# A change to a kernel

A Trainium2 kernel in raw Bass. Each change is traced through the code before it is run; then its result is given, and at the end why.

## The inputs

The reference program's inputs, by name, type and shape:

~~~text
x: float32 [50000, 96]
src: int32 [50000]
dst: int32 [50000]
edge_attr_4: float32 [50000, 4]
L1_gnn_W_node: float32 [96, 96]
L1_gnn_b_node: float32 [96]
L1_gnn_g_node: float32 [96]
L1_gnn_beta_node: float32 [96]
L1_gnn_W_edge: float32 [4, 96]
L1_gnn_b_edge: float32 [96]
L1_gnn_g_edge: float32 [96]
L1_gnn_beta_edge: float32 [96]
L1_gnn_W_msg: float32 [288, 96]
L1_gnn_b_msg: float32 [96]
L1_gnn_g_msg: float32 [96]
L1_gnn_beta_msg: float32 [96]
~~~

## The kernel

This version passes the check below. Parts that the changes do not touch are left out, as marked.

~~~python
import concourse.bass as bass
from concourse import mybir
from contextlib import ExitStack
F32 = mybir.dt.float32
I32 = mybir.dt.int32
ALU = mybir.AluOpType
ACT = mybir.ActivationFunctionType
AXX = mybir.AxisListType.X
P = 128
N = 50000
E = 50000
C = 96
ED = 4
EPS = 1e-5
W = 4
NODE_GROUPS = 98
NWIN = W * NODE_GROUPS
NPAD = NWIN * P
FULL_WIN = N // P
REST = N - FULL_WIN * P
T = 8
EDGE_GROUPS = 50
EPAD = EDGE_GROUPS * T * P
PAD_DST = NPAD
DUMP = NPAD + 1
TABLE_ROWS = NPAD + 1 + P
R = 15
ROW_GROUPS = FULL_WIN // R
CHUNK = E // (2 * EDGE_GROUPS)
NCHUNK = 2 * EDGE_GROUPS
SLOTS = 2
WP_E = 96
ROW = C + 2
HI, LO = 13, 32
A1 = C + 1
NACC = 2
# ... lines 37 to 43 left out
def wait(engine, sem, value):
    if not (isinstance(value, int) and value <= 0):
        engine.wait_ge(sem, value)
def is_last(i, n):
    return isinstance(i, int) and i == n - 1
def program(nc, x, src_g, dst_g, dst_row, dst_line, ea_t, ea_g, valid, w_node, b_node, g_node, beta_node, w_edge, b_edge,
            g_edge, beta_edge, w_msg, b_msg, g_msg, beta_msg, out):
    h1_tab = nc.dram_tensor("h1_tab", [N, C], F32, kind="Internal").ap()
    p_tab = nc.dram_tensor("p_tab", [NPAD, C], F32, kind="Internal").ap()
    q_tab = nc.dram_tensor("q_tab", [NPAD + 1, C], F32, kind="Internal").ap()
    sums = [nc.dram_tensor(f"sums{a}", [TABLE_ROWS, A1], F32, kind="Internal").ap() for a in range(NACC)]
    edge_rows = nc.dram_tensor("edge_rows", [EPAD, ROW], F32, kind="Internal").ap()
    src_p = nc.dram_tensor("src_p", [P, EDGE_GROUPS * T], I32, kind="Internal").ap()
    dst_q = nc.dram_tensor("dst_q", [P, EDGE_GROUPS * T], I32, kind="Internal").ap()
    msgs = [nc.dram_tensor(f"msgs{a}", [TABLE_ROWS, C], F32, kind="Internal").ap() for a in range(NACC)]
    whole = ExitStack()
    with whole:
        def keep(name, shape, dt=F32):
            return whole.enter_context(nc.sbuf_tensor(name, shape, dt))
        x1 = keep("x1", [P, NWIN * C])
        ident = keep("ident", [P, P])
        ones = keep("ones", [P, P])
        earlier = keep("earlier", [P, P])
        eps = keep("eps", [P, 1])
        dump_row = keep("dump_row", [P, 1])
        w_cat = keep("w_cat", [A1, 3 * C])
# ... lines 70 to 74 left out
        rows4 = keep("rows4", [P, 4 * C])
        kept = keep("kept", [P, NODE_GROUPS, 3 * W])
        grams = keep("grams", [C, 2, A1])
        starts = keep("starts", [1, 416], I32)
        flag = keep("flag", [1, 1], I32)
        line = keep("line", [P, P])
        v = Shared()
        v.edge_rows, v.src_p, v.dst_q, v.dst_line = edge_rows, src_p, dst_q, dst_line
        v.starts, v.flag, v.line, v.ea_g = starts, flag, line, ea_g
        v.x, v.src_g, v.dst_g, v.dst_row = x, src_g, dst_g, dst_row
        v.ea_t, v.valid, v.w_node, v.b_node = ea_t, valid, w_node, b_node
        v.g_node, v.beta_node, v.w_edge, v.b_edge = g_node, beta_node, w_edge, b_edge
        v.g_edge, v.beta_edge, v.w_msg, v.b_msg = g_edge, beta_edge, w_msg, b_msg
        v.g_msg, v.beta_msg, v.out, v.h1_tab = g_msg, beta_msg, out, h1_tab
        v.p_tab, v.q_tab, v.sums, v.msgs = p_tab, q_tab, sums, msgs
        v.x1, v.ident, v.ones, v.earlier = x1, ident, ones, earlier
        v.eps, v.dump_row, v.w_cat, v.w_ef = eps, dump_row, w_cat, w_ef
        v.w_e, v.be, v.ge, v.bte = w_e, be, ge, bte
        v.gn, v.btn, v.gm, v.btm = gn, btn, gm, btm
# ... lines 94 to 101 stand in the diff
    edges(nc, v, second=True)
    norm_rows_phase(nc, v)
    nodes(nc, v, last=True)
def setup_phase(nc, v):
    H = 2
    STEPS = ROW_GROUPS // H
    span = R * C
    main = FULL_WIN * P
    with ExitStack() as st:
        def sb(name, shape, dt=F32):
            return st.enter_context(nc.sbuf_tensor(name, shape, dt))
        def sem(name):
# ... lines 114 to 120 stand in the diff
        ids, consts = sem("ids"), sem("consts")
        weights, weights2 = sem("weights"), sem("weights2")
        x_in = [sem(f"x_in{u}") for u in range(H)]
        h_out = [sem(f"h_out{u}") for u in range(H)]
# ... lines 125 to 131 stand in the diff
        steps = STEPS
        with nc.Block() as block:
            @block.sync
            def _(sp):
                for dst, s in ((v.w_cat[0:C, 0:C], v.w_msg[0:C, :]), (v.w_cat[0:C, C:2 * C], v.w_msg[C:2 * C, :]),
                               (v.w_cat[0:C, 2 * C:], v.w_node[:, :]), (v.w_ef[:, :], v.w_msg[2 * C:3 * C, :]),
                               (v.w_e[:, :], v.w_edge[:, :]), (v.w_cat[C:A1, 2 * C:], v.b_node.rearrange("(a n) -> a n", a=1)),
                               (v.be, v.b_edge.rearrange("(n a) -> n a", a=1)), (v.ge, v.g_edge.rearrange("(n a) -> n a", a=1)),
                               (v.bte, v.beta_edge.rearrange("(n a) -> n a", a=1)), (v.gn, v.g_node.rearrange("(n a) -> n a", a=1)),
# ... lines 141 to 143 left out
                    sp.dma_start(dst, s).then_inc(weights, 16)
                def step(i):
                    for u in range(H):
                        g = H * i + u
                        wait(sp, x_free, g - H + 1)
                        sp.dma_start(xin[:, u, :], xv[:, bass.ds(g * span, span)]).then_inc(x_in[u], 16)
                loop(sp, steps, step)
                sp.wait_ge(x_free, ROW_GROUPS)
                sp.dma_start(xin[0:REST, 0, 0:C], v.x[main:N, :]).then_inc(rest_in, 16)
            @block.gpsimd
            def _(pool):
                pool.memset(v.ident[:, :], 0.0).then_inc(ids, 1)
# ... lines 156 to 185 stand in the diff
                    last = dve.bn_stats(bn[0:rows, u, r, :], xi[0:rows, r * C:(r + 1) * C])
                last.then_inc(chain, 1)
                m = [mom[0:rows, k, 0:nrow] for k in range(8)]
                me, se, mo, so = (bn[0:rows, u, 0:nrow, k] for k in (1, 2, 4, 5))
                wait(dve, chain, 5 * g + 1)
                dve.tensor_tensor(m[0], me, mo, ALU.add)
                dve.tensor_tensor(m[1], me, mo, ALU.subtract)
                dve.tensor_tensor(m[2], se, so, ALU.add).then_inc(chain, 1)
                wait(dve, chain, 5 * g + 2)
                dve.scalar_tensor_tensor(m[3], m[1], 0.25, m[1], ALU.mult, ALU.mult).then_inc(chain, 1)
                wait(dve, chain, 5 * g + 3)
                dve.scalar_tensor_tensor(m[4], m[2], 1.0 / C, m[3], ALU.mult, ALU.add).then_inc(var_ready, 1)
                wait(dve, std_ready, g + 1)
                dve.reciprocal(m[6], m[5]).then_inc(chain, 1)
                wait(dve, chain, 5 * g + 4)
                dve.scalar_tensor_tensor(m[7], m[0], -0.5, m[6], ALU.mult, ALU.mult).then_inc(chain, 1)
                wait(dve, chain, 5 * g + 5)
                wait(dve, h_out[u], 16 * stores)
                for r in range(nrow):
                    last = dve.tensor_scalar(xo[0:rows, r * C:(r + 1) * C], xi[0:rows, r * C:(r + 1) * C],
                                             m[6][:, r:r + 1], m[7][:, r:r + 1], ALU.mult, ALU.add)
                last.then_inc(x_free, 1)
            @block.vector
            def _(dve):
                dve.memset(v.w_cat[C:A1, 0:C], 0.0).then_inc(pads, 1)
                dve.memset(pad_row, -1e30).then_inc(pads, 1)
                def step(i):
                    for u in range(H):
                        norm(dve, P, R, xin[:, u, :], xout[:, u, :], u, H * i + u, x_in[u], 16 * (i + 1), i)
                loop(dve, steps, step)
                norm(dve, REST, 1, xin[:, 0, :], xout[:, 0, :], 0, ROW_GROUPS, rest_in, 16, STEPS)
            @block.scalar
            def _(act):
# ... lines 219 to 225 stand in the diff
                                   bias=v.eps[0:rows, :]).then_inc(std_ready, 1)
                def step(i):
                    for u in range(H):
                        g = H * i + u
                        root(P, R, g)
                        wait(act, x_free, g + 1)
                        act.activation(xout[:, u, :], xout[:, u, :], ACT.Relu).then_inc(h_ready, 1)
                        wait(act, h_ready, g + 1)
                        act.dma_start(hv[:, bass.ds(g * span, span)], xout[:, u, :]).then_inc(h_out[u], 16)
                loop(act, steps, step)
                root(REST, 1, ROW_GROUPS)
                act.wait_ge(x_free, ROW_GROUPS + 1)
                act.activation(xout[0:REST, 0, 0:C], xout[0:REST, 0, 0:C], ACT.Relu).then_inc(h_ready, 1)
                act.wait_ge(h_ready, ROW_GROUPS + 1)
                act.dma_start(v.h1_tab[main:N, :], xout[0:REST, 0, 0:C]).then_inc(rest_out, 16)
# ... lines 241 to 246 stand in the diff
        def sem(name):
            return st.enter_context(nc.semaphore(name + "p"))
        def part(dt, lo, n, rows=P):
            t = v.x1[0:rows, lo:lo + n]
            return t if dt == F32 else t.bitcast(dt)
        dg, sg, da, db = (part(I32, k * NT, NT) for k in range(4))
        hi, lo, t0, t1, t2, t3 = (part(I32, (4 + k) * NT, NT) for k in range(6))
        hif, lof, up = (part(F32, (10 + k) * NT, NT) for k in range(3))
# ... lines 255 to 257 left out
        base = 14 * NT + NT * (HI + LO) // 2
# ... lines 259 to 261 left out
        cnt, incl, one, sc = part(F32, o, 416, 1), part(F32, o + 416, 416, 1), part(F32, o + 832, 416, 1), part(F32, o + 1248, 8, 1)
# ... lines 263 to 265 left out
        loaded, chain, hot, crossed, moved, summed, stored = (sem(n) for n in ("loaded", "chain", "hot", "crossed", "moved", "summed", "stored"))
        with nc.Block() as block:
            @block.sync
            def _(sp):
                sp.dma_start(dg, v.dst_g).then_inc(loaded, 16)
                sp.dma_start(sg, v.src_g).then_inc(loaded, 16)
                sp.dma_start(da, v.dst_line[:, 0:EPAD].rearrange("a (p c) -> (a p) c", p=P)).then_inc(loaded, 16)
                sp.dma_start(db, v.dst_line[:, 1:EPAD + 1].rearrange("a (p c) -> (a p) c", p=P)).then_inc(loaded, 16)
                sp.wait_ge(crossed, 1)
                for k in range(T):
                    sp.dma_start(blocks[:, k * HI * LO:(k + 1) * HI * LO],
                                 cross[k * HI:(k + 1) * HI, k * LO:(k + 1) * LO]).then_inc(moved, 16)
                sp.wait_ge(stored, 32)
            @block.scalar
            def _(act):
                act.wait_ge(chain, 12)
                act.dma_start(v.src_p, t0).then_inc(stored, 16)
                act.dma_start(v.dst_q, t3).then_inc(stored, 16)
                act.wait_ge(stored, 32)
            @block.vector
            def _(dve):
# ... lines 287 to 328 left out
            def _(pe):
                pe.wait_ge(hot, 1)
                def step(i):
                    m = pe.matmul(ps[0:T * HI, 0:T * LO], oh_hi[:, bass.ds(i * T * HI, T * HI)],
                                  oh_lo[:, bass.ds(i * T * LO, T * LO)], start=isinstance(i, int) and i == 0,
                                  stop=is_last(i, EDGE_GROUPS), skip_group_check=True)
                    if is_last(i, EDGE_GROUPS):
                        m.then_inc(summed, 1)
                loop(pe, EDGE_GROUPS, step)
                pe.wait_ge(hot, 2)
                pe.matmul(ps1[0:1, 0:1], ups, v.ones[:, 0:1], start=True, stop=True).then_inc(summed, 1)
class EdgeStats:
    def __init__(self, nc, v, st, at):
        def sem(name):
            return st.enter_context(nc.semaphore(name + "e"))
# ... lines 344 to 399 left out
class Messages:
    def __init__(self, nc, v, st, got, gotq, msg, gathered, msg_free):
        def sb(name, shape):
            return st.enter_context(nc.sbuf_tensor(name + "m", shape, F32))
        def sem(name):
            return st.enter_context(nc.semaphore(name + "m"))
        def bank(name, n=1):
            return st.enter_context(nc.psum_tensor(name + "m", [P, n * 512], F32))
        self.v, self.got, self.gotq, self.msg, self.gathered = v, got, gotq, msg, gathered
# ... lines 409 to 411 left out
        self.ps_ef, self.ps_msg, self.ps_gram = bank("ps_ef", self.HB), bank("ps_msg", self.HB), bank("ps_gram")
        self.ea_in, self.ef_mm, self.ef_relu, self.msg_mm, self.with_p, self.with_q, self.ready, self.gram_done, self.ones, self.out = (
            sem(n) for n in ("ea_in", "ef_mm", "ef_relu", "msg_mm", "with_p", "with_q", "ready", "gram_done", "ones", "out"))
# ... lines 415 to 433 left out
    def gram(self, pe, i, u, k):
        first = isinstance(i, int) and i == 0 and u == 0 and k == 0
        end = is_last(i, EDGE_GROUPS // 2) and u == 1 and k == T - 1
        m = pe.matmul(self.ps_gram[0:C, 0:A1], self.msg(u, k, 0, C), self.msg(u, k, 0, A1), start=first, stop=end,
                      skip_group_check=True)
        if k == T - 1:
            m.then_inc(self.gram_done, 1)
    def edge_relu(self, act, g):
        HB = self.HB
        for h in range(HB):
            wait(act, self.ef_mm, HB * g + h + 1)
            wait(act, self.msg_mm, HB * (g - 1) + h + 1)
            act.activation(self.ef[:, h * 512:h * 512 + 512], self.ps_ef[0:C, h * 512:h * 512 + 512], ACT.Relu,
                           bias=self.v.be).then_inc(self.ef_relu, 1)
# ... lines 448 to 457 left out
    def message_relu(self, act, g, u):
        for h in range(self.HB):
            wait(act, self.with_q, self.HB * g + h + 1)
            self.msg_free(act, g)
            act.activation(self.msg(u, slice(4 * h, 4 * h + 4), 0, C), self.got[:, u, 4 * h:4 * h + 4, 0:C],
                           ACT.Relu).then_inc(self.ready, 1)
    def finish_dve(self, dve):
        dve.wait_ge(self.gram_done, EDGE_GROUPS)
        dve.tensor_copy(self.v.grams[:, 1, :], self.ps_gram[0:C, 0:A1]).then_inc(self.out, 1)
        dve.wait_ge(self.out, 1)
def gather_phase(nc, v, second):
    H = 2
    STEPS = EDGE_GROUPS // H
    tag = "g2" if second else "g1"
    with ExitStack() as st:
        def sb(name, shape, dt=F32):
            return st.enter_context(nc.sbuf_tensor(name + tag, shape, dt))
        def sem(name):
            return st.enter_context(nc.semaphore(name + tag))
        idx = [sb("src", [P, H, T], I32), sb("row", [P, H, T], I32)]
        dst = sb("dst", [P, H, T], I32)
        got = sb("got", [P, H, T, C if second else ROW])
        gotq = sb("gotq", [P, H, T, C]) if second else None
        rows = sb("rows", [P, H, T, ROW]) if second else got
        idx_in = [sem(f"idx_in{u}") for u in range(H)]
        gathered = [sem(f"gathered{u}") for u in range(H)]
        stored = [sem(f"stored{u}") for u in range(H)]
        dst_set, turn, ready = sem("dst_set"), sem("turn"), sem("ready")
        tables = [v.p_tab, v.q_tab] if second else [v.h1_tab]
        indices = [v.src_p, v.dst_q] if second else [v.src_g]
        NI = len(tables)
        def msg(u, k, c0, c1):
            return rows[:, u, k, c0:c1]
        if second:
            m = Messages(nc, v, st, got, gotq, msg, gathered, lambda act, g: wait(act, m.gram_done, g - 1))
        else:
            es = EdgeStats(nc, v, st, 0)
        with nc.Block() as block:
# ... lines 496 to 504 stand in the diff
                    if second:
                        m.load(sp, g)
# ... lines 507 to 519 stand in the diff
                    loads(i, 1)
                    store(i, 0)
                    if not is_last(i, STEPS):
                        loads(i + 1, 0)
                    store(i, 1)
                loop(sp, STEPS, step)
                if not second:
                    es.finish_sp(sp)
                for u in range(H):
                    sp.wait_ge(stored[u], 16 * STEPS)
            @block.gpsimd
            def _(pool):
                def step(i):
                    for u in range(H):
                        wait(pool, idx_in[u], 16 * (NI + 1) * (i + 1))
                        if second:
                            wait(pool, m.ready, m.HB * (2 * i + u - 1))
                        else:
                            wait(pool, stored[u], 16 * i)
# ... lines 539 to 546 left out
            def _(dve):
                for u in range(H):
                    dve.memset(rows[:, u, :, C:A1], 1.0).then_inc(ready, 1)
                def step(i):
                    for u in range(H):
                        wait(dve, idx_in[u], 16 * (NI + 1) * (i + 1))
                        wait(dve, stored[u], 16 * i)
                        dve.tensor_copy(rows[:, u, :, A1], dst[:, u, :]).then_inc(dst_set, 1)
                        if second:
                            m.add_parts(dve, i, u)
                        else:
                            es.take(dve, i, u)
# ... lines 559 to 561 left out
            def _(pe):
                pe.wait_ge(ready, H)
                def step(i):
# ... lines 565 to 580 left out
                def step(i):
                    for u in range(H):
                        if second:
                            m.edge_relu(act, 2 * i + u)
                            wait(act, stored[u], 16 * i)
                            m.message_relu(act, 2 * i + u, u)
                        else:
                            es.relus(act, i, u)
# ... lines 589 to 592 left out
    H = 2
    STEPS = EDGE_GROUPS // H
# ... lines 595 to 599 left out
        def sb(name, shape, dt=F32):
            return st.enter_context(nc.sbuf_tensor(name + tag, shape, dt))
        def sem(name):
            return st.enter_context(nc.semaphore(name + tag))
        def bank(name, n=1):
            return st.enter_context(nc.psum_tensor(name + tag, [P, n * 512], F32))
        src, dst, rows = (sb(n, [P, H, T], I32) for n in ("src", "dst", "rows"))
# ... lines 607 to 615 left out
            tot = sb("tot", [P, H, T, C])
# ... lines 617 to 628 left out
        gathered = [sem(f"gathered{u}") for u in range(H)]
        added = [sem(f"added{a}") for a in range(NACC)]
        floats, marked, differ, masked, rows_ready = (sem(n) for n in ("floats", "marked", "differ", "masked", "rows_ready"))
        totals, copied, turn, ready = (sem(n) for n in ("totals", "copied", "turn", "ready"))
# ... lines 633 to 688 left out
                def step(i):
                    gather(i, 1)
                    scatter(i, 0)
                    if not is_last(i, STEPS):
                        gather(i + 1, 0)
                    scatter(i, 1)
# ... lines 695 to 775 left out
                def step(i):
                    for u in range(H):
                        if second:
                            m.edge_relu(act, H * i + u)
                            m.message_relu(act, H * i + u, u)
                        else:
                            es.relus(act, i, u)
# ... lines 783 to 785 left out
def scattered_node_phase(nc, v, last):
    H = 2
    STEPS = NODE_GROUPS // H
# ... lines 789 to 791 left out
    WP = W * P
    with ExitStack() as st:
        def sb(name, shape, dt=F32):
            return st.enter_context(nc.sbuf_tensor(name + tag, shape, dt))
        def sem(name):
            return st.enter_context(nc.semaphore(name + tag))
        def bank(name, n=1):
            return st.enter_context(nc.psum_tensor(name + tag, [P, n * 512], F32))
        xs = sb("xs", [P, H, W, C])
        sa, sb_ = sb("sa", [P, H, W, width]), sb("sb", [P, H, W, width])
        xn = sb("xn", [P, H, W, C])
        ht = sb("ht", [A1, H, WP])
        ps_t, ps_o = bank("ps_t", H), bank("ps_o", H if last else W)
        mine = sb("mine", [P, H, 3 * W])
        y = sb("y", [P, H, W, C if last else A1])
        if last:
            fin = sb("fin", [P, H, W, C])
        else:
            pq = sb("pq", [P, H, W, 2 * C])
            bn, mom = sb("bn", [P, H, W, 6]), sb("mom", [P, H, 8, W])
# ... lines 812 to 817 left out
        stored = [sem(f"stored{u}") for u in range(H)]
        xw = v.x[0:FULL_WIN * P, :].rearrange("(w p) f -> p w f", p=P)
# ... lines 820 to 824 left out
        with nc.Block() as block:
# ... lines 826 to 946 left out
            def _(pe):
                if not last:
                    pe.wait_ge(ready, H)
                def step(i):
                    for u in range(H):
# ... lines 952 to 965 left out
                        else:
# ... lines 967 to 972 left out
                            for w in range(W):
                                first = isinstance(i, int) and i == 0 and u == 0 and w == 0
                                end = is_last(i, STEPS) and u == H - 1 and w == W - 1
                                m = pe.matmul(ps_gram[0:C, 0:A1], y[:, u, w, 0:C], y[:, u, w, :], start=first, stop=end,
                                              skip_group_check=True)
# ... lines 978 to 980 left out
            def _(act):
                def step(i):
                    for u in range(H):
# ... lines 984 to 991 left out
                        if last:
# ... lines 993 to 996 left out
                            if is_last(i, STEPS) and u == H - 1:
                                k = FULL_WIN - W * g
                                act.dma_start(v.out[W * g * P:FULL_WIN * P, :].rearrange("(w p) f -> p w f", p=P),
                                              fin[:, u, 0:k, :]).then_inc(stored[u], 16)
                                act.dma_start(v.out[FULL_WIN * P:N, :], fin[0:REST, u, k, :]).then_inc(stored[u], 16)
                            else:
                                act.dma_start(v.out[bass.ds(g * WP, WP), :].rearrange("(w p) f -> p w f", p=P),
                                              fin[:, u, :, :]).then_inc(stored[u], 16)
                        else:
                            o = ps_o[:, :].rearrange("p (w c) -> p w c", w=W)
                            wait(act, stored[u], 32 * i)
                            act.activation(pq[:, u, :, :], o[:, :, 0:2 * C], ACT.Copy).then_inc(pq_ready, 1)
                            wait(act, gram_done, g - 1)
                            act.activation(y[:, u, :, 0:C], o[:, :, 2 * C:3 * C], ACT.Relu).then_inc(y_ready, 1)
                            wait(act, pq_ready, g + 1)
                            for t, part in ((v.p_tab, pq[:, u, :, 0:C]), (v.q_tab, pq[:, u, :, C:2 * C])):
                                act.dma_start(t[bass.ds(g * WP, WP), :].rearrange("(p w) f -> p w f", w=W), part
                                              ).then_inc(stored[u], 16)
# ... lines 1015 to 1020 stand in the diff
        scrap = st.enter_context(nc.sbuf_tensor("scrap_n", [C, C], F32))
        ps = st.enter_context(nc.psum_tensor("ps_rows", [P, 512], F32))
        chain, std_ready, diag_ready, rows_mm = (st.enter_context(nc.semaphore(n)) for n in ("chain_n", "std_n", "diag_n", "rows_n"))
        s = v.small
        with nc.Block() as block:
            @block.vector
            def _(dve):
                n = [0]
                def link(ins):
# ... lines 1030 to 1051 left out
            def _(act):
                for l in range(2):
                    act.wait_ge(chain, 8 * l + 4)
                    act.activation(s[:, 9 * l + 4:9 * l + 5], s[:, 9 * l + 3:9 * l + 4], ACT.Sqrt, bias=v.eps[0:C, :]).then_inc(std_ready, 1)
            @block.tensor
            def _(pe):
                pe.wait_ge(diag_ready, 4)
                pe.matmul(ps[:, 0:4 * C], v.ones[0:C, :], diag[:, :, :].rearrange("p k c -> p (k c)"),
                          start=True, stop=True).then_inc(rows_mm, 1)
_OUT = ((N, C), "float32")
def kernel(x, src, dst, edge_attr_4, L1_gnn_W_node, L1_gnn_b_node, L1_gnn_g_node, L1_gnn_beta_node, L1_gnn_W_edge,
# ... lines 1063 to 1066 left out
    def padded(a, fill):
# ... lines 1068 to 1070 left out
    valid = np.zeros((1, NPAD), np.float32)
# ... lines 1072 to 1091 left out
~~~

## The check

Each version is built for the chip and then run in the instruction-level simulator with its race detector on. The run must end, and the outputs must be finite and agree with the reference within bounds. A version can fail by a data race, a semaphore race, a deadlock, NaN or inf, wrong values, a read of memory that it has not written, or a refusal by the build. The simulator fills memory that was never written with NaN and refuses most reads of bytes that still belong to an earlier tile. The race detector takes semaphore waits and drains, with what follows from them, as order. Queue order serves between TensorE's matmuls and transposes, except in the row-tile case below; on another engine it does not order a compute instruction's write after an earlier compute instruction's read, whatever the distance. It also counts as data races, when nothing orders them, two engines on one PSUM bank and 32-partition quadrant, reads included; two matmuls from different row tiles of one tiling mode into one bank and quadrant; and two Pool instructions in which different Q7 cores both read or both write the same 16 partitions, the cores being counted from each operand's start partition. A wait on an engine's compute instruction covers its earlier compute instructions. Most reads of SBUF or PSUM bytes last written under another tensor's name are refused, padding included.

## Change 1, to the kernel above

~~~diff
--- before.py
+++ after.py
@@ -94,8 +94,10 @@
         v.small, v.rows4, v.kept, v.grams = small, rows4, kept, grams
         setup_phase(nc, v)
         plan_phase(nc, v)
-        layers(nc, v, fast=False)
+        layers(nc, v, fast=True)
 def layers(nc, v, fast):
+    if not fast:
+        zero_phase(nc, v)
     edges, nodes = (gather_phase, sorted_node_phase) if fast else (scatter_phase, scattered_node_phase)
     edges(nc, v, second=False)
     nodes(nc, v, last=False)
@@ -114,7 +116,6 @@
             return st.enter_context(nc.semaphore(name))
         xin = v.x1[:, 0:H * span].rearrange("p (u c) -> p u c", u=H)
         xout = v.x1[:, H * span:2 * H * span].rearrange("p (u c) -> p u c", u=H)
-        zero = v.x1[:, 2 * H * span:2 * H * span + 32 * A1]
         pad_row = v.x1[0:1, 17000:17000 + C]
         bn = sb("bn", [P, H, R, 6])
         mom = sb("mom", [P, 8, R])
@@ -125,7 +126,7 @@
         chain, var_ready, std_ready, xn_ready, h_ready = (sem(n) for n in ("chain", "var_ready", "std_ready", "xn_ready", "h_ready"))
         x_free = sem("x_free")
         pads = sem("pads")
-        zeroed = sem("zeroed")
+        padded = sem("padded")
         rest_in, rest_out = sem("rest_in"), sem("rest_out")
         xv = v.x[0:main, :].rearrange("(p t) f -> p (t f)", p=P)
         hv = v.h1_tab[0:main, :].rearrange("(p t) f -> p (t f)", p=P)
@@ -156,30 +157,19 @@
                 pool.memset(v.earlier[:, :], 1.0).then_inc(ids, 1)
                 pool.memset(v.ones[:, :], 1.0).then_inc(ids, 1)
                 pool.memset(v.eps[:, :], EPS).then_inc(ids, 1)
-                pool.memset(zero, 0.0).then_inc(ids, 1)
                 pool.iota(v.dump_row[:, :], [[0, 1]], base=DUMP, channel_multiplier=1,
                           allow_small_or_imprecise_dtypes=True).then_inc(ids, 1)
                 pool.iota(v.line[:, :], [[1, P]], base=0, channel_multiplier=0,
                           allow_small_or_imprecise_dtypes=True).then_inc(ids, 1)
-                pool.wait_ge(ids, 7)
+                pool.wait_ge(ids, 6)
                 pool.affine_select(out=v.ident[:, :], in_=v.ident[:, :], compare_op=ALU.not_equal, fill=1.0,
                                    base=0, pattern=[[-1, P]], channel_multiplier=1).then_inc(consts, 1)
                 pool.affine_select(out=v.earlier[:, :], in_=v.earlier[:, :], compare_op=ALU.is_gt, fill=0.0,
                                    base=0, pattern=[[-1, P]], channel_multiplier=1).then_inc(consts, 1)
                 pool.wait_ge(consts, 2)
-                n_zero = 0
-                for tab, wdt in [(s, A1) for s in v.sums] + [(m, C) for m in v.msgs]:
-                    rows = TABLE_ROWS // P
-                    for r0 in range(0, rows, 32):
-                        r1 = min(r0 + 32, rows)
-                        pool.dma_start(tab[r0 * P:r1 * P, :].rearrange("(p r) f -> p (r f)", p=P),
-                                       zero[:, 0:(r1 - r0) * wdt]).then_inc(zeroed, 16)
-                        n_zero += 1
-                    pool.dma_start(tab[rows * P:TABLE_ROWS, :], zero[0:TABLE_ROWS - rows * P, 0:wdt]).then_inc(zeroed, 16)
-                    n_zero += 1
                 pool.wait_ge(pads, 2)
-                pool.dma_start(v.q_tab[PAD_DST:PAD_DST + 1, :], pad_row).then_inc(zeroed, 16)
-                pool.wait_ge(zeroed, 16 * (n_zero + 1))
+                pool.dma_start(v.q_tab[PAD_DST:PAD_DST + 1, :], pad_row).then_inc(padded, 16)
+                pool.wait_ge(padded, 16)
             def norm(dve, rows, nrow, xi, xo, u, g, loaded, loads, stores):
                 wait(dve, loaded, loads)
                 for r in range(nrow):
@@ -219,7 +209,7 @@
                 act.dma_start(v.rows4[0:1, C:2 * C], v.b_msg.rearrange("(a n) -> a n", a=1)).then_inc(weights2, 16)
                 act.wait_ge(weights, 16 * 14)
                 act.wait_ge(weights2, 16)
-                act.wait_ge(ids, 7)
+                act.wait_ge(ids, 6)
                 def root(rows, nrow, g):
                     wait(act, var_ready, g + 1)
                     act.activation(mom[0:rows, 5, 0:nrow], mom[0:rows, 4, 0:nrow], ACT.Sqrt,
@@ -241,6 +231,28 @@
                 for u in range(H):
                     act.wait_ge(h_out[u], 16 * steps)
                 act.wait_ge(rest_out, 16)
+def zero_phase(nc, v):
+    BR = 32
+    rows = TABLE_ROWS // P
+    zero = v.x1[:, 0:BR * A1]
+    with nc.semaphore("blank") as blank, nc.semaphore("zeroed") as zeroed:
+        with nc.Block() as block:
+            @block.vector
+            def _(dve):
+                dve.memset(zero, 0.0).then_inc(blank, 1)
+            @block.sync
+            def _(sp):
+                sp.wait_ge(blank, 1)
+                n = 0
+                for tab, wdt in [(s, A1) for s in v.sums] + [(m, C) for m in v.msgs]:
+                    for r0 in range(0, rows, BR):
+                        r1 = min(r0 + BR, rows)
+                        sp.dma_start(tab[r0 * P:r1 * P, :].rearrange("(p r) f -> p (r f)", p=P),
+                                     zero[:, 0:(r1 - r0) * wdt]).then_inc(zeroed, 16)
+                        n += 1
+                    sp.dma_start(tab[rows * P:TABLE_ROWS, :], zero[0:TABLE_ROWS - rows * P, 0:wdt]).then_inc(zeroed, 16)
+                    n += 1
+                sp.wait_ge(zeroed, 16 * n)
 def plan_phase(nc, v):
     NT = EDGE_GROUPS * T
     with ExitStack() as st:
@@ -496,9 +508,10 @@
             @block.sync
             def _(sp):
                 def loads(i, u):
-                    wait(sp, gathered[u], 16 * NI * T * i)
-                    wait(sp, dst_set, 2 * i + u - 1)
-                    g = 2 * i + u
+                    g = H * i + u
+                    read, copied = 16 * NI * T * i, g - 1
+                    wait(sp, gathered[u], read)
+                    wait(sp, dst_set, copied)
                     for ix, src in zip(idx, indices):
                         sp.dma_start(ix[:, u, :], src[:, bass.ds(g * T, T)]).then_inc(idx_in[u], 16)
                     sp.dma_start(dst[:, u, :], v.dst_g[:, bass.ds(g * T, T)]).then_inc(idx_in[u], 16)
@@ -507,13 +520,14 @@
                     else:
                         es.load(sp, i, u)
                 def store(i, u):
-                    g = 2 * i + u
+                    g = H * i + u
+                    first_row, copied = g * T * P, g + 1
                     if second:
                         wait(sp, m.ready, m.HB * (g + 1))
                     else:
                         wait(sp, gathered[u], 16 * T * (i + 1))
-                    wait(sp, dst_set, g + 1)
-                    sp.dma_start(v.edge_rows[bass.ds(g * T * P, T * P), :].rearrange("(p k) c -> p (k c)", p=P),
+                    wait(sp, dst_set, copied)
+                    sp.dma_start(v.edge_rows[bass.ds(first_row, T * P), :].rearrange("(p k) c -> p (k c)", p=P),
                                  rows[:, u, :, :].rearrange("p k c -> p (k c)")).then_inc(stored[u], 16)
                 loads(0, 0)
                 def step(i):
@@ -1015,6 +1029,365 @@
                 loop(act, STEPS, step)
                 act.wait_ge(stored[0], (1 if last else 2) * 16 * STEPS)
                 act.wait_ge(stored[1], (16 * STEPS + 16) if last else 32 * STEPS)
+def sorted_node_phase(nc, v, last):
+    H = 2
+    STEPS = NODE_GROUPS // H
+    tag = "sd" if last else "sc"
+    WP = W * P
+    RS = W * SLOTS
+    with ExitStack() as st:
+        def sb(name, shape, dt=F32):
+            return st.enter_context(nc.sbuf_tensor(name + tag, shape, dt))
+        def sem(name):
+            return st.enter_context(nc.semaphore(name + tag))
+        def bank(name, n=1):
+            return st.enter_context(nc.psum_tensor(name + tag, [P, n * 512], F32))
+        er = sb("er", [WP_E, H, W, SLOTS * ROW])
+        base = sb("base", [WP_E, RS])
+        rel = sb("rel", [WP_E, H, RS])
+        hot = sb("hot", [WP_E, H, RS, P])
+        xn = sb("xn", [P, H, W, C])
+        ht = sb("ht", [A1, H, WP])
+        mine = sb("mine", [P, H, 3 * W])
+        y = sb("y", [P, H, W, C if last else A1])
+        ps_agg, ps_t = bank("ps_agg", H), bank("ps_t")
+        if last:
+            tot = sb("tot", [P, H, W, C])
+            fin = sb("fin", [P, H, W, C])
+            ps_o = bank("ps_o", 1)
+        else:
+            xs = sb("xs", [P, H, W, C])
+            pq = sb("pq", [P, H, W, 2 * C])
+            bn, mom = sb("bn", [P, H, W, 6]), sb("mom", [P, H, 8, W])
+            ps_o = bank("ps_o", W)
+            ps_gram = bank("ps_gram")
+        names = ("base_set", "rel_ready", "hot_ready", "agg_mm", "deg_chain", "x1_ready", "stats_chain", "var_ready",
+                 "std_ready", "rstd_ready", "scaled", "xn_ready", "t_mm", "ht_ready", "o_mm", "pq_ready", "y_ready",
+                 "gram_done", "kept_it", "took", "agg_used", "tot_chain", "tot_ready", "pool_chain", "y_scaled",
+                 "fin_ready", "turn", "act_turn", "sp_turn", "ready")
+        (base_set, rel_ready, hot_ready, agg_mm, deg_chain, x1_ready, stats_chain, var_ready, std_ready, rstd_ready,
+         scaled, xn_ready, t_mm, ht_ready, o_mm, pq_ready, y_ready, gram_done, kept_it, took, agg_used, tot_chain,
+         tot_ready, pool_chain, y_scaled, fin_ready, turn, act_turn, sp_turn, ready) = (sem(n) for n in names)
+        rows_in = [sem(f"rows_in{u}") for u in range(H)]
+        x_in = [sem(f"x_in{u}") for u in range(H)]
+        stored = [sem(f"stored{u}") for u in range(H)]
+        xw = v.x[0:FULL_WIN * P, :].rearrange("(w p) f -> p w f", p=P)
+        K_END = FULL_WIN - W * (NODE_GROUPS - 1)
+        def at(i, u, d):
+            return i + (u + d) // H, (u + d) % H
+        def pipe(engine, body):
+            body(0)
+            body(1)
+            with engine.Fori(2, STEPS - 1) as i:
+                body(i)
+            body(STEPS - 1)
+        def is_first(i, u):
+            return isinstance(i, int) and i == 0 and u == 0
+        def is_end(i, u):
+            return is_last(i, STEPS) and u == H - 1
+        def before(i, u):
+            return None if is_first(i, u) else at(i, u, -1)
+        def after(i, u, d=1):
+            a = at(i, u, d)
+            return None if isinstance(a[0], int) and a[0] >= STEPS else a
+        with nc.Block() as block:
+            @block.sync
+            def _(sp):
+                def load_rows(i, u):
+                    g = H * i + u
+                    _, first_rows = nc.values_load_multi_w_load_instructions(
+                        v.starts[0:1, bass.ds(W * g, W)], engines=(sp.engine,), min_val=0, max_val=E,
+                        skip_runtime_bounds_check_because="sums of counts of E edges are at most E")
+                    wait(sp, agg_mm, g - 1)
+                    sp.sem_inc(sp_turn, 1)
+                    for w in range(W):
+                        sp.dma_start(er[:, u, w, :], v.edge_rows[bass.ds(first_rows[w], WP_E * SLOTS), :]
+                                     .rearrange("(p r) c -> p (r c)", p=WP_E)).then_inc(rows_in[u], 16)
+                def load_x(i, u):
+                    g = H * i + u
+                    wait(sp, kept_it, g - 1)
+                    wait(sp, xn_ready, g - 1)
+                    if is_end(i, u):
+                        k = K_END
+                        sp.dma_start(xs[:, u, 0:k, :], xw[:, FULL_WIN - k:FULL_WIN, :]).then_inc(x_in[u], 16)
+                        sp.dma_start(xs[0:REST, u, k, :], v.x[FULL_WIN * P:N, :]).then_inc(x_in[u], 16)
+                        nothing = v.valid[0:1, N:N + C]
+                        sp.dma_start(xs[REST:P, u, k, :], nothing.to_broadcast([P - REST, C])).then_inc(x_in[u], 16)
+                        sp.dma_start(xs[:, u, k + 1, :], nothing.to_broadcast([P, C])).then_inc(x_in[u], 16)
+                        assert k + 2 == W
+                        wait(sp, o_mm, g - 1)
+                        sp.dma_start(ht[C:A1, u, :], v.valid[:, g * WP:(g + 1) * WP]).then_inc(x_in[u], 16)
+                    else:
+                        sp.dma_start(xs[:, u, :, :], xw[:, bass.ds(W * g, W), :]).then_inc(x_in[u], 16)
+                def store(i, u):
+                    g = H * i + u
+                    if last:
+                        wait(sp, fin_ready, g + 1)
+                        if is_end(i, u):
+                            k = K_END
+                            sp.dma_start(v.out[W * g * P:FULL_WIN * P, :].rearrange("(w p) f -> p w f", p=P),
+                                         fin[:, u, 0:k, :]).then_inc(stored[u], 16)
+                            sp.dma_start(v.out[FULL_WIN * P:N, :], fin[0:REST, u, k, :]).then_inc(stored[u], 16)
+                        else:
+                            sp.dma_start(v.out[bass.ds(g * WP, WP), :].rearrange("(w p) f -> p w f", p=P),
+                                         fin[:, u, :, :]).then_inc(stored[u], 16)
+                    else:
+                        wait(sp, pq_ready, g + 1)
+                        for t, c0 in ((v.p_tab, 0), (v.q_tab, W * C)):
+                            sp.dma_start(t[bass.ds(g * WP, WP), :].rearrange("(p w) f -> p (w f)", w=W),
+                                         pq[:, u, :, :].rearrange("p w c -> p (w c)")[:, c0:c0 + W * C]).then_inc(stored[u], 16)
+                load_rows(0, 0)
+                load_rows(0, 1)
+                if not last:
+                    load_x(0, 0)
+                def step(i):
+                    for u in range(H):
+                        if after(i, u, 2):
+                            load_rows(*after(i, u, 2))
+                        if after(i, u) and not last:
+                            load_x(*after(i, u))
+                        if before(i, u):
+                            store(*before(i, u))
+                pipe(sp, step)
+                store(STEPS - 1, H - 1)
+                for u in range(H):
+                    sp.wait_ge(stored[u], (16 * STEPS + 16 * u) if last else 32 * STEPS)
+            @block.gpsimd
+            def _(pool):
+                def take_factors(i, u):
+                    g = H * i + u
+                    wait(pool, xn_ready, g - 1)
+                    pool.sem_inc(turn, 1)
+                    pool.tensor_copy(mine[:, u, :], v.kept[:, bass.ds(g, 1), :].rearrange("p a c -> p (a c)")).then_inc(took, 1)
+                def node_part(i, u):
+                    g = H * i + u
+                    a_node, c_node = (v.rows4[:, k * C:(k + 1) * C].unsqueeze(1).to_broadcast([P, W, C]) for k in (0, 1))
+                    wait(pool, y_ready, g + 1)
+                    pool.tensor_tensor(y[:, u, :, :], y[:, u, :, :], a_node, ALU.mult).then_inc(pool_chain, 1)
+                    wait(pool, pool_chain, 2 * g + 1)
+                    pool.tensor_tensor(y[:, u, :, :], y[:, u, :, :], c_node, ALU.add).then_inc(pool_chain, 1)
+                    wait(pool, pool_chain, 2 * g + 2)
+                    pool.sem_inc(turn, 1)
+                    pool.tensor_tensor(y[:, u, :, :].rearrange("p w c -> p (w c)"), y[:, u, :, :].rearrange("p w c -> p (w c)"),
+                                       v.x1[:, bass.ds(g * W * C, W * C)], ALU.add).then_inc(y_scaled, 1)
+                if last:
+                    take_factors(0, 0)
+                def step(i):
+                    for u in range(H):
+                        g = H * i + u
+                        if last:
+                            if after(i, u):
+                                take_factors(*after(i, u))
+                            if before(i, u):
+                                node_part(*before(i, u))
+                        else:
+                            wait(pool, x1_ready, g + 1)
+                            wait(pool, scaled, g + 1)
+                            pool.sem_inc(turn, 1)
+                            pool.tensor_copy(v.x1[:, bass.ds(g * W * C, W * C)], xs[:, u, :, :].rearrange("p w c -> p (w c)"))
+                            pool.tensor_copy(v.kept[:, bass.ds(g, 1), :].rearrange("p a c -> p (a c)"), mine[:, u, :]).then_inc(kept_it, 1)
+                pipe(pool, step)
+                if last:
+                    node_part(STEPS - 1, H - 1)
+            @block.vector
+            def _(dve):
+                for r in range(SLOTS):
+                    for w in range(W):
+                        dve.memset(base[:, w * SLOTS + r:w * SLOTS + r + 1], float(w * P))
+                if not last:
+                    for u in range(H):
+                        dve.memset(ht[C:A1, u, :], 1.0)
+                        dve.memset(y[:, u, :, C:A1], 1.0)
+                dve.sem_inc(ready, 1)
+                dve.drain().then_inc(base_set, 1)
+                def one_hot(i, u):
+                    g = H * i + u
+                    wait(dve, rows_in[u], 16 * W * (i + 1))
+                    wait(dve, base_set, g + 1)
+                    dst = er[:, u, :, :].rearrange("p w (r c) -> p (w r) c", r=SLOTS)[:, :, A1]
+                    dve.tensor_tensor(rel[:, u, :], dst, base[:, :], ALU.subtract).then_inc(rel_ready, 1)
+                    wait(dve, rel_ready, g + 1)
+                    wait(dve, agg_mm, g - 1)
+                    dve.tensor_scalar(base[:, :], base[:, :], float(WP), None, ALU.add).then_inc(base_set, 1)
+                    dve.tensor_tensor(hot[:, u, :, :], rel[:, u, :].unsqueeze(2).to_broadcast([WP_E, RS, P]),
+                                      v.line[0:WP_E, :].unsqueeze(1).to_broadcast([WP_E, RS, P]), ALU.is_equal).then_inc(hot_ready, 1)
+                def sums(u):
+                    return ps_agg[:, u * 512:u * 512 + W * A1].rearrange("p (w c) -> p w c", w=W)
+                def make_x1(i, u):
+                    g = H * i + u
+                    m = [mom[:, u, k, :] for k in range(8)]
+                    agg = sums(u)
+                    wait(dve, agg_mm, g + 1)
+                    wait(dve, kept_it, g - 1)
+                    dve.tensor_copy(mine[:, u, 2 * W:], agg[:, :, C])
+                    dve.tensor_scalar(m[0], agg[:, :, C], 1.0, None, ALU.max).then_inc(deg_chain, 1)
+                    wait(dve, deg_chain, 2 * g + 1)
+                    dve.reciprocal(m[1], m[0]).then_inc(deg_chain, 1)
+                    wait(dve, deg_chain, 2 * g + 2)
+                    wait(dve, x_in[u], 16 * STEPS + 4 * 16 if is_end(i, u) else 16 * (i + 1))
+                    for w in range(W):
+                        op = dve.scalar_tensor_tensor(xs[:, u, w, :], agg[:, w, 0:C], m[1][:, w:w + 1], xs[:, u, w, :],
+                                                      ALU.mult, ALU.add)
+                    op.then_inc(x1_ready, 1)
+                    wait(dve, x1_ready, g + 1)
+                    for w in range(W):
+                        op = dve.bn_stats(bn[:, u, w, :], xs[:, u, w, :])
+                    op.then_inc(stats_chain, 1)
+                    wait(dve, stats_chain, 3 * g + 1)
+                    me, se, mo, so = (bn[:, u, :, k] for k in (1, 2, 4, 5))
+                    dve.tensor_tensor(m[2], me, mo, ALU.add)
+                    dve.tensor_tensor(m[3], me, mo, ALU.subtract)
+                    dve.tensor_tensor(m[4], se, so, ALU.add).then_inc(stats_chain, 1)
+                    wait(dve, stats_chain, 3 * g + 2)
+                    dve.scalar_tensor_tensor(m[5], m[3], 0.25, m[3], ALU.mult, ALU.mult).then_inc(stats_chain, 1)
+                    wait(dve, stats_chain, 3 * g + 3)
+                    dve.scalar_tensor_tensor(m[6], m[4], 1.0 / C, m[5], ALU.mult, ALU.add).then_inc(var_ready, 1)
+                def factors(i, u):
+                    g = H * i + u
+                    wait(dve, std_ready, g + 1)
+                    dve.reciprocal(mine[:, u, 0:W], mom[:, u, 7, :]).then_inc(rstd_ready, 1)
+                    wait(dve, rstd_ready, g + 1)
+                    dve.scalar_tensor_tensor(mine[:, u, W:2 * W], mom[:, u, 2, :], -0.5, mine[:, u, 0:W], ALU.mult, ALU.mult
+                                             ).then_inc(scaled, 1)
+                def message_part(i, u):
+                    g = H * i + u
+                    a_msg, c_msg = (v.rows4[:, k * C:(k + 1) * C] for k in (2, 3))
+                    agg = sums(u)
+                    wait(dve, agg_mm, g + 1)
+                    wait(dve, fin_ready, g - 1)
+                    dve.tensor_tensor(tot[:, u, :, :], agg[:, :, 0:C], a_msg.unsqueeze(1).to_broadcast([P, W, C]),
+                                      ALU.mult).then_inc(tot_chain, 1)
+                    wait(dve, tot_chain, g + 1)
+                    for w in range(W):
+                        op = dve.scalar_tensor_tensor(tot[:, u, w, :], c_msg, agg[:, w, C:A1], tot[:, u, w, :], ALU.mult, ALU.add)
+                    op.then_inc(agg_used, 1)
+                def finish(i, u):
+                    g = H * i + u
+                    wait(dve, agg_used, g + 1)
+                    wait(dve, stored[u], 16 * i)
+                    wait(dve, y_scaled, g + 1)
+                    dve.tensor_tensor(fin[:, u, :, :], tot[:, u, :, :], y[:, u, :, :], ALU.add).then_inc(fin_ready, 1)
+                one_hot(0, 0)
+                def step(i):
+                    for u in range(H):
+                        if last:
+                            message_part(i, u)
+                            if after(i, u):
+                                one_hot(*after(i, u))
+                            if before(i, u):
+                                finish(*before(i, u))
+                        else:
+                            make_x1(i, u)
+                            if after(i, u):
+                                one_hot(*after(i, u))
+                            factors(i, u)
+                pipe(dve, step)
+                if last:
+                    finish(STEPS - 1, H - 1)
+                else:
+                    dve.wait_ge(gram_done, NODE_GROUPS)
+                    dve.tensor_copy(v.grams[:, 0, :], ps_gram[0:C, 0:A1]).then_inc(ready, 1)
+                    dve.wait_ge(ready, 2)
+            @block.tensor
+            def _(pe):
+                pe.wait_ge(base_set, 1)
+                def aggregate(i, u):
+                    g = H * i + u
+                    wait(pe, hot_ready, g + 1)
+                    wait(pe, agg_used if last else x1_ready, g - 1)
+                    for w in range(W):
+                        for r in range(SLOTS):
+                            m = pe.matmul(ps_agg[:, u * 512 + w * A1:u * 512 + (w + 1) * A1], hot[:, u, w * SLOTS + r, :],
+                                          er[:, u, w, r * ROW:r * ROW + A1], start=r == 0, stop=r == SLOTS - 1)
+                    m.then_inc(agg_mm, 1)
+                def turn_rows(i, u):
+                    g = H * i + u
+                    wait(pe, xn_ready, g + 1)
+                    wait(pe, ht_ready, g)
+                    for w in range(W):
+                        m = pe.transpose(ps_t[0:C, w * P:(w + 1) * P], xn[:, u, w, :], v.ident[:, :])
+                    m.then_inc(t_mm, 1)
+                def products(i, u):
+                    g = H * i + u
+                    wait(pe, ht_ready, g + 1)
+                    wait(pe, y_ready, g)
+                    if is_end(i, u) and not last:
+                        wait(pe, x_in[u], 16 * STEPS + 4 * 16)
+                    for w in range(W):
+                        if last:
+                            m = pe.matmul(ps_o[:, w * C:(w + 1) * C], ht[:, u, w * P:(w + 1) * P], v.w_cat[:, 2 * C:],
+                                          start=True, stop=True)
+                        else:
+                            m = pe.matmul(ps_o[:, w * 512:w * 512 + 3 * C], ht[:, u, w * P:(w + 1) * P], v.w_cat[:, :],
+                                          start=True, stop=True)
+                    m.then_inc(o_mm, 1)
+                def gram(i, u):
+                    g = H * i + u
+                    wait(pe, y_ready, g + 1)
+                    for w in range(W):
+                        m = pe.matmul(ps_gram[0:C, 0:A1], y[:, u, w, 0:C], y[:, u, w, :], start=is_first(i, u) and w == 0,
+                                      stop=is_end(i, u) and w == W - 1, skip_group_check=True)
+                    m.then_inc(gram_done, 1)
+                aggregate(0, 0)
+                def step(i):
+                    for u in range(H):
+                        if before(i, u):
+                            products(*before(i, u))
+                        if after(i, u):
+                            aggregate(*after(i, u))
+                        turn_rows(i, u)
+                        if before(i, u) and not last:
+                            gram(*before(i, u))
+                pipe(pe, step)
+                products(STEPS - 1, H - 1)
+                if not last:
+                    gram(STEPS - 1, H - 1)
+            @block.scalar
+            def _(act):
+                def norm(i, u):
+                    g = H * i + u
+                    if last:
+                        wait(act, took, g + 1)
+                    else:
+                        wait(act, scaled, g + 1)
+                    wait(act, t_mm, g - 1)
+                    if last:
+                        act.sem_inc(act_turn, 1)
+                    for w in range(W):
+                        rows = v.x1[:, bass.ds(g * W * C + w * C, C)] if last else xs[:, u, w, :]
+                        op = act.activation(xn[:, u, w, :], rows, ACT.Identity, scale=mine[:, u, w:w + 1],
+                                            bias=mine[:, u, W + w:W + w + 1])
+                    op.then_inc(xn_ready, 1)
+                def outputs(i, u):
+                    g = H * i + u
+                    wait(act, o_mm, g + 1)
+                    if last:
+                        wait(act, fin_ready, g - 1)
+                        act.activation(y[:, u, :, :], ps_o[:, 0:W * C].rearrange("p (w c) -> p w c", w=W), ACT.Relu).then_inc(y_ready, 1)
+                    else:
+                        o = ps_o[:, :].rearrange("p (w c) -> p w c", w=W)
+                        wait(act, stored[u], 32 * i)
+                        pq_ = pq[:, u, :, :].rearrange("p w c -> p (w c)").rearrange("p (t w c) -> p w t c", t=2, w=W)
+                        act.activation(pq_, o[:, :, 0:2 * C].rearrange("p w (t c) -> p w t c", t=2), ACT.Copy).then_inc(pq_ready, 1)
+                        wait(act, gram_done, g - 1)
+                        act.activation(y[:, u, :, 0:C], o[:, :, 2 * C:3 * C], ACT.Relu).then_inc(y_ready, 1)
+                def turned(i, u):
+                    g = H * i + u
+                    wait(act, t_mm, g + 1)
+                    wait(act, o_mm, g - 1)
+                    act.activation(ht[0:C, u, :], ps_t[0:C, :], ACT.Relu).then_inc(ht_ready, 1)
+                def step(i):
+                    for u in range(H):
+                        if not last:
+                            g = H * i + u
+                            wait(act, var_ready, g + 1)
+                            act.activation(mom[:, u, 7, :], mom[:, u, 6, :], ACT.Sqrt, bias=v.eps[:, :]).then_inc(std_ready, 1)
+                        norm(i, u)
+                        if before(i, u):
+                            outputs(*before(i, u))
+                        turned(i, u)
+                pipe(act, step)
+                outputs(STEPS - 1, H - 1)
 def norm_rows_phase(nc, v):
     with ExitStack() as st:
         diag = st.enter_context(nc.sbuf_tensor("diag", [C, 4, C], F32))
~~~

### Trace

1. Hunks in order.
- `layers(..., fast=True)`; `zero_phase` only when not fast. The phases become `gather_phase` and `sorted_node_phase`.
- `setup_phase`: `zero` and its memset go, `ids` 7 becomes 6, the table-zeroing DMAs go, `zeroed` becomes `padded`.
- New `zero_phase`: `v.x1`, `blank`, `zeroed`, tables `sums` and `msgs`. Not called when fast.
- `gather_phase`: names for wait values in `loads` and `store`.
- New `sorted_node_phase`: `er, base, rel, hot, xn, ht, mine, y`, then `xs, pq, bn, mom` or `tot, fin`; banks `ps_agg, ps_t, ps_o, ps_gram`; about thirty semaphores.

2. Setup counts. Pool increments on `ids`: ident, earlier, ones, eps, dump_row, line, so 6, matching both waits. The pad row DMA still follows `pool.wait_ge(pads, 2)`, and `padded` reaches 16 with one DMA. The removed `zeroed` wait covered only tables that the fast path does not print a use of. Closed.

3. Gather renames. `H*i+u` equals `2*i+u` since H=2; `copied = g - 1` in `loads` and `g + 1` in `store` are the old values. For i=0,u=0 the waits are 0 and -1, skipped; for i=1,u=0 they are `16*NI*T` and 1, which frees the indices and `dst[:,0]` of group 0. The store waits for data and for `dst_set`, and `dst_set` also covers the earlier DVE memset of the ones column. `EdgeStats` and much of `Messages` are left out and cannot be traced.

4. Space. `x1` takes 37632*4 = 150528 bytes per partition; the other printed persistent tensors add roughly 12 KiB. The first sorted phase adds er 6272, hot 8192, xn 3072, ht 4096, y 3104, xs 3072, pq 6144 and under 1 KiB more, about 34 KiB. The sum is well under the roughly 208 KiB that the Trainium skill's SBUF page calls usable. PSUM, first call: 2+1+4+1 = 8 banks, exactly full. Last call: 2+1+1 = 4.

5. Could `er` loads run out of `edge_rows`? The largest start is 50000; 192 rows end at 50192, under EPAD = 51200. All 50 groups of 1024 rows are stored. Pad edges carry dst 50176; the last window base is 391*128 = 50048, so rel is 128 and no column of `line` matches. Whether dst is sorted, and the making of `starts`, sit in left-out lines.

6. `rows_in[u]` gets 4*16 per trip; `one_hot` waits `16*W*(i+1)`. `load_rows` for g=2 waits `agg_mm` 1, so aggregate 0 has read `er[:,0]`; that aggregate waited on `hot_ready` 1, after DVE read the dst column. `base_set`: drain gives 1, and each `one_hot` adds 1 after `rel_ready`, so the value g+1 is right at g=0, 1 and 195. Ordered.

7. Accumulation in `ps_agg`. Four windows of 97 columns use 388 of 512 in one bank per u. `start=r == 0` for w=1 clears bits over the whole bank, as the PSUM page of the Trainium skill has it, but clears no data, and window 0 is already finished. r=1 then adds on bits just set. Correct sums.

8. First call, `x_in` at the end: K_END = 390-388 = 2. For u=1 there are 48 ordinary loads (768), then two x loads, two blanks and the `ht` validity row, 5*16 = 80, total 848. The wait is `16 * STEPS + 4 * 16` = 784+64 = 848. The counts agree.

9. First call, reuse of buffers. `load_x` waits `kept_it` and `xn_ready` at g-1, so Pool and Scalar are done with `xs` of g-2. `norm` waits `t_mm` g-1 before rewriting `xn`; `turned` waits `o_mm` g-1 before `ht`; `outputs` waits `gram_done` g-1 before `y`; `products` waits `y_ready` g before `ps_o`; `turn_rows` waits `ht_ready` g before `ps_t`. `aggregate` waits `x1_ready` g-1, covering all DVE reads of that bank. Each closes on its named wait.

10. Could the first call lock up? At g, DVE does make_x1(g), one_hot(g+1), factors(g); PE does products(g-1), aggregate(g+1), turn_rows(g), gram(g-1); Scalar does root(g), norm(g), outputs(g-1), turned(g). products(g-1) needs `ht_ready` g and `y_ready` g-1, both from Scalar's previous turn. aggregate(g+1) needs one_hot(g+1), which DVE issues before factors. SP's load_x for g=195 needs `o_mm` 194, from products(193) at turn 194. No cycle appears.

11. First call, rows of `ht` (97 partitions). `turned` writes `ht[0:C, u, :]`, partitions 0-95. Partition 96 comes from `dve.memset(ht[C:A1, u, :], 1.0)`, and at the end from `v.valid`. The PE's `base_set` wait follows the DVE drain. All 97 rows are written before the first product.

12. Same question for the last call, where the tensor is `htsd`. The memset stands under `if not last:`, so it is not emitted. The validity DMA lies in `load_x`, called only under `if not last` or `and not last`. `turned` still writes only `ht[0:C, u, :]`. Nothing printed in this fully shown function writes partition 96 of `htsd`.

13. Is partition 96 read then? `products`, branch `last`: `pe.matmul(ps_o[:, w * C:(w + 1) * C], ht[:, u, w * P:(w + 1) * P], v.w_cat[:, 2 * C:], ...)`. `ht[:, ...]` takes all A1 = 97 partitions and `w_cat` has 97 rows, row 96 being `b_node`. So the contraction includes row 96. The read happens first at i=0, u=1, products(0,0), on every schedule.

14. Could earlier ones serve? The first call's `htsc` may have stood at the same address, but it was another tensor, released with its ExitStack; this matmul's read of bytes last written under another name is refused. If those bytes were never written, they are NaN. Neither reading gives a legal operand.

15. The rest of the last call, briefly. `y` has only C columns there, so its missing ones column is not needed. `mine` comes from `take_factors`; `tot` and `fin` are written before use; `fin_ready` and `stored` (784 and 800) match 49 stores plus one extra for u=1. `message_part(g)` waits `fin_ready` g-1 and finish(g-1) follows it, so that pipeline advances.

16. Weighing. The certain fault is the bias row of `htsd`, read by the first output matmul of the last node phase without any write under that name. Earlier phases show no printed fault; the left-out gather and plan lines and the ordering of input edges remain unseen risks. The forecast is a refused read of unwritten or stale memory, with NaN as the nearest alternative label.

Verdict before the run: it reads memory that it has not written, or goes out of bounds (chance of passing: 4 in 100).

### Result

The version read memory that it had not written, or went out of bounds.

~~~text
RuntimeError: Attempt to read data for sbuf tensor htsd (id: 56) accessed memory that's potentially conflicting with
  - rowsg2 (line 486, 
~~~

## Trying a fix

Steps 12 and 13 found this: `htsd` is the last call's `ht`, whose partition 96 nobody writes, so `products` reads bytes still marked `rowsg2`. The message is cut after "line 486". Both calls need row 96 set to one for the bias, while `y` needs its extra column only in the first.

~~~diff
--- before.py
+++ after.py
@@ -1195,7 +1195,7 @@
                     for w in range(W):
                         dve.memset(base[:, w * SLOTS + r:w * SLOTS + r + 1], float(w * P))
-                if not last:
-                    for u in range(H):
-                        dve.memset(ht[C:A1, u, :], 1.0)
+                for u in range(H):
+                    dve.memset(ht[C:A1, u, :], 1.0)
+                    if not last:
                         dve.memset(y[:, u, :, C:A1], 1.0)
                 dve.sem_inc(ready, 1)
~~~

The memset now fills partition 96 of both `ht` halves in the last call, and the drain behind `base_set` orders it before every PE read. `turned` writes only partitions 0 to 95, so nothing overwrites the ones and no count or space total changes. Padding rows get the bias too, but they are not stored. The remaining risk is a second fault later in the last call, which had not run past its first product; its printed waits close. Chance of passing: 90 in 100.

The patched version passed the check.

The run confirms that writing partition 96 of `htsd` removes the refused read, and that no later fault stops the last call in the check; the patched version was not run on a chip. With ones in row 96 the outputs agree with the reference, as `b_node` in row 96 of `v.w_cat` asks. The patch cures the fault by supplying the missing write, adds no wait and gives up nothing of the change.

## Why change 1 failed

The rule that decides the case comes from the check: most reads of SBUF or PSUM bytes last written under another tensor's name are refused, this matmul operand's included.

Before the change the last call went to `scattered_node_phase`; what filled this row there lies in left-out lines, likely a write of its own.

A chip would be harmed as well, by the code itself: the bias would be scaled by leftover data instead of 1.0 (not run).

The trace in hindsight. Steps 12 and 13 decided it, and they hold.

Steps 2, 6 and 10 each hold a false statement. Steps 6 and 10 take 195 as the last group, but `NODE_GROUPS` is 98 and `STEPS` 49, so the last g is 97: `one_hot` there waits for `base_set` 98, and the last `load_x` waits for `o_mm` 96, from products(95) at turn 96. Both conclusions stand with these numbers. Step 2 says the removed `zeroed` wait "covered only tables that the fast path does not print a use of"; its count was `16 * (n_zero + 1)`, and the extra one was the `q_tab` pad row, whose table the fast path uses. `padded` keeps that wait, so the step's result stands.

Step 14 left open whose bytes lay there; the message settled it. Steps 3 and 5 left unseen lines unjudged, and the patched version passed with them as they stand. The trace named no second fault, and none showed.

To carry over. When one phase function serves two calls through a flag, check for each flag value that every partition a matmul operand covers, a bias row of ones included, is written under that call's tensor name before the first read.
